# A change to a kernel

A Trainium2 kernel in raw Bass. Each change is traced through the code before it is run; then its result is given, and at the end why.

## The inputs

The reference program's inputs, by name, type and shape:

~~~text
L0_attn_x: float32 [8, 512, 128]
L0_attn_Wq: float32 [128, 128]
L0_attn_Wk: float32 [128, 128]
L0_attn_Wv: float32 [128, 128]
L0_ffn_Wqkv: float32 [6, 128, 3072]
L0_ffn_q_scale: float32 [6, 64]
L0_ffn_k_scale: float32 [6, 64]
L0_ffn_Wo: float32 [6, 1024, 128]
L0_ffn_ln_g: float32 [6, 128]
L0_ffn_ln_b: float32 [6, 128]
L0_ffn_W1: float32 [6, 128, 682]
L0_ffn_b1: float32 [6, 682]
L0_ffn_W2: float32 [6, 341, 128]
L0_ffn_b2: float32 [6, 128]
~~~

## The kernel

This version passes the check below. Parts that the changes do not touch are left out, as marked.

~~~python
from contextlib import ExitStack
import concourse.bass as bass
import numpy as np
from concourse import mybir
ALU = mybir.AluOpType
ACT = mybir.ActivationFunctionType
AX = mybir.AxisListType
F32 = mybir.dt.float32
F16 = mybir.dt.float16
BF16 = mybir.dt.bfloat16
P = 128
B, T, C = 8, 512, 128
NT = T // P
H1 = 16
D1 = C // H1
SLOT = 32
G1 = H1 * SLOT // P
SCALE1 = float(C) ** -0.5
GH = P // SLOT
MAXROW = 3 * D1
MAXES = 2 * NT
QUADS = G1 * NT
AHEAD = (((), (0, 1)), ((2,), (3,)), ((4,), (5,)), ((6,), (7,)))
DEPTH = 6
H, D, WIN = 16, 64, 32
INNER = H * D
QK_SCALE = 8.0
HH = H // 2
HP = HH // 2
NW = P // WIN
UNITS = NT * 2
ITERS = DEPTH * B
FF = C * 4 * 2 // 3
FCH = [min(P, FF - c * P) for c in range(-(-FF // P))]
NF = len(FCH)
PAD = WIN
COLS = PAD + T + 4
EPS = 1e-5
NEG = -1e30
def constants():
# ... lines 41 to 69 left out
    }
def need(eng, sem, value):
    if isinstance(value, int) and value <= 0:
        return
    eng.wait_ge(sem, value)
def build(nc, x, wq1_d, wk1_d, wv1_d, wqkv_d, qs_d, ks_d, wo_d, lng_d, lnb_d, w1_d, b1_d, w2_d, b2_d,
          rot_d, masks_d, ident_d, parts_d, out):
    with ExitStack() as ctx:
        def sb(name, shape, dt=F32):
            return ctx.enter_context(nc.sbuf_tensor(name, shape, dt))
        def sem(name):
            return ctx.enter_context(nc.semaphore(name))
        stream = sb("stream", [P, B * COLS])
        x1 = sb("x1", [P, B * NT, C])
        ident = sb("ident", [P, P])
        identb = sb("identb", [P, P], BF16)
# ... lines 86 to 95 left out
        wv1 = sb("wv1", [P, C])
        xin = sb("xin", [P, NT, C])
        x1t = sb("x1t", [P, T])
        qk1 = sb("qk1", [P, 2, G1, T], F16)
# ... lines 100 to 106 left out
        rl1 = sb("rl1", [P, NT * GH])
        y1 = sb("y1", [P, NT, C])
        bn = sb("bn", [P, NT, 6])
        mv = sb("mv", [P, NT, 2])
        vv1 = sb("vv1", [P, NT])
        rs1 = sb("rs1", [P, NT])
        wqkv = sb("wqkv", [P, 3 * INNER])
        wo = sb("wo", [P, INNER // P, C])
# ... lines 115 to 123 left out
        b2 = sb("b2", [P, DEPTH])
        xs = sb("xs", [P, PAD + T])
        heads_qk = sb("heads_qk", [P, 4 * 2 * HH * D])
        sq, qkn, qkc, qks_ = (heads_qk[:, i * 2 * HH * D:(i + 1) * 2 * HH * D].rearrange("p (h d) -> p h d", d=D)
                              for i in range(4))
        kz = heads_qk[:].bitcast(F16).rearrange("p (g r t) -> p g r t", g=G1, r=GH)
        ss = sb("ss", [P, 2 * HH])
        cl = sb("cl", [P, 2 * HH])
        rn = sb("rn", [P, 2 * HH])
        qkr = sb("qkr", [P, 2 * HH, D])
        qT = sb("qT", [P, HP, P])
        kT = sb("kT", [P, 2 * HP, PAD + T])
        vwin = p1_vwin[:].rearrange("p (a w n) -> p a w n", a=4, w=NW)
        mx = sb("mx", [P, HH])
        sm = sb("sm", [P, HH, 2 * WIN])
        pr = sb("pr", [P, 2, HH, 2 * WIN])
        lsum = sb("lsum", [P, HH])
        rl = sb("rl", [P, HH])
        pT = sb("pT", [P, HP, P])
        on = sb("on", [P, HH, D])
        oT = sb("oT", [P, 2, HP, P])
        fd = sb("fd", [P, T])
        fsq = sb("fsq", [P, T])
        fv = sb("fv", [P, NT])
        frs = sb("frs", [P, NT])
        fdg = sb("fdg", [P, NT, P])
        fxn = sb("fxn", [P, T])
        fxa = sb("fxa", [P, T])
        fg = sb("fg", [P, NF, T])
        fh = sb("fh", [P, NF, T])
        banks = ctx.enter_context(nc.psum_tensor("banks", [P, 8, 512], F32))
        QK, VB, TR, SB_, PO, OB, FB = banks[:, 0:2, :], banks[:, 2, :], banks[:, 3, :], banks[:, 4, :], \
            banks[:, 5, :], banks[:, 6, :], banks[:, 7, :]
        consts_in, params_in, w1nat_in, xin_in, x1_in = sem("consts_in"), sem("params_in"), sem("w1nat_in"), sem("xin_in"), sem("x1_in")
        wqkv_in, wo_in, w1_in, w2_in, qks_in = sem("wqkv_in"), sem("wo_in"), sem("w1_in"), sem("w2_in"), sem("qks_in")
        zeroed, bf_ready = sem("zeroed"), sem("bf_ready")
        wt_done, wt_copied = sem("wt_done"), sem("wt_copied")
        xt1_done, xt1_copied = sem("xt1_done"), sem("xt1_copied")
        pj1_done, hi1_done, lo1_done, kz_done = sem("pj1_done"), sem("hi1_done"), sem("lo1_done"), sem("kz_done")
        v1_done, v1_copied = sem("v1_done"), sem("v1_copied")
        s1_done, mx1_done, neg1_done, mt1_done, qm1_done = (
            sem("s1_done"), sem("mx1_done"), sem("neg1_done"), sem("mt1_done"), sem("qm1_done"))
        st1_done, exp1_done, pv1_done, ot1_copied, on1_done, rl1_done, part1_done = (
            sem("st1_done"), sem("exp1_done"), sem("pv1_done"), sem("ot1_copied"), sem("on1_done"), sem("rl1_done"),
            sem("part1_done"))
        ln1_chain, stats1_done, rs1_done = sem("ln1_chain"), sem("stats1_done"), sem("rs1_done")
        back1_done, stream_in = sem("back1_done"), sem("stream_in")
        xs_done, proj_done, v_done, sq_done, v_copied = sem("xs_done"), sem("proj_done"), sem("v_done"), sem("sq_done"), sem("v_copied")
        red_done, clamp_done, rn_done, norm_qk, cos_done, sin_done, rot_done, tab_done = (
            sem("red_done"), sem("clamp_done"), sem("rn_done"), sem("norm_qk"), sem("cos_done"), sem("sin_done"), sem("rot_done"), sem("tab_done"))
        kt_done, qt_done, kt_copied, qt_copied = sem("kt_done"), sem("qt_done"), sem("kt_copied"), sem("qt_copied")
        s_even, pv_odd, edge_zeroed = sem("s_even"), sem("pv_odd"), sem("edge_zeroed")
        s_done, max_done, sub_done, exp_done = sem("s_done"), sem("max_done"), sem("sub_done"), sem("exp_done")
        pt_done, pt_copied, pv_done, sum_done, rl_done, o_done = (
            sem("pt_done"), sem("pt_copied"), sem("pv_done"), sem("sum_done"), sem("rl_done"), sem("o_done"))
        ot_done, ot_copied, y_done, y_added = sem("ot_done"), sem("ot_copied"), sem("y_done"), sem("y_added")
        mean_done, dev_done, fsq_done, var_done, fv_done, frs_done, dg_done, bc_done, xn_done, xa_done = (
            sem("mean_done"), sem("dev_done"), sem("fsq_done"), sem("var_done"), sem("fv_done"), sem("frs_done"),
            sem("dg_done"), sem("bc_done"), sem("xn_done"), sem("xa_done"))
        gate_done, gelu_done, up_done, h_done, down_done, ff_added = (
            sem("gate_done"), sem("gelu_done"), sem("up_done"), sem("h_done"), sem("down_done"), sem("ff_added"))
        flat_done, back_done, fin_sum, fin_stats, fin_aggr, fin_var, fin_rs, fin_done, stored = (
            sem("flat_done"), sem("back_done"), sem("fin_sum"), sem("fin_stats"), sem("fin_aggr"), sem("fin_var"), sem("fin_rs"), sem("fin_done"), sem("stored"))
        N_CONST = 4
        def plain(eng):
            eng.wait_ge(consts_in, 16 * N_CONST)
        def batch(b, lo, n):
            return bass.ds(b * COLS + lo, n)
        block = ctx.enter_context(nc.Block())
        @block.sync
        def _(sp):
            sp.dma_start(ident[:], ident_d).then_inc(consts_in, 16)
            sp.dma_start(masks[:], masks_d).then_inc(consts_in, 16)
            sp.dma_start(parts[:], parts_d).then_inc(consts_in, 16)
            for i, w in enumerate((wq1_d, wk1_d, wv1_d)):
                sp.dma_start(w1nat[:, i, :], w).then_inc(w1nat_in, 16)
            sp.dma_start(rot[:].rearrange("p a b -> p (a b)"), rot_d).then_inc(consts_in, 16)
            def load_qkv(l):
                sp.dma_start(wqkv[:], wqkv_d[bass.ds(l, 1)].rearrange("a p n -> p (a n)")).then_inc(wqkv_in, 16)
            def load_scales(l):
                sp.dma_start(qks[:, 0:D], qs_d[bass.ds(l, 1), :].broadcast_to([P, D])).then_inc(qks_in, 16)
                sp.dma_start(qks[:, D:2 * D], ks_d[bass.ds(l, 1), :].broadcast_to([P, D])).then_inc(qks_in, 16)
            def load_out(l):
                sp.dma_start(wo[:], wo_d[bass.ds(l, 1)].rearrange("a (t p) n -> p (a t) n", p=P)).then_inc(wo_in, 16)
            def load_ff(l):
                sp.dma_start(w1[:], w1_d[bass.ds(l, 1)].rearrange("a p n -> p (a n)")).then_inc(w1_in, 16)
                for c in range(NF):
                    sp.dma_start(w2[0:FCH[c], c, :],
                                 w2_d[bass.ds(l, 1), c * P:c * P + FCH[c], :].rearrange("a p n -> p (a n)")
                                 ).then_inc(w2_in, 16)
            def load_x(b):
                sp.dma_start(xin[:], x[bass.ds(b, 1)].rearrange("a (t p) c -> p (a t) c", p=P)).then_inc(xin_in, 16)
            load_x(0)
            sp.dma_start(x1[:], x.rearrange("b (t p) c -> p (b t) c", p=P)).then_inc(x1_in, 16)
            load_qkv(0)
            load_scales(0)
            load_out(0)
            load_ff(0)
            for l in range(DEPTH):
                sp.dma_start(lng[:, l:l + 1], lng_d[l, :].rearrange("(p a) -> p a", a=1)).then_inc(params_in, 16)
                sp.dma_start(lnb[:, l:l + 1], lnb_d[l, :].rearrange("(p a) -> p a", a=1)).then_inc(params_in, 16)
                sp.dma_start(b2[:, l:l + 1], b2_d[l, :].rearrange("(p a) -> p a", a=1)).then_inc(params_in, 16)
                for c in range(NF):
                    for dst, at in ((b1a, 0), (b1g, FF)):
                        sp.dma_start(dst[0:FCH[c], c, l:l + 1],
                                     b1_d[l, at + c * P:at + c * P + FCH[c]].rearrange("(p a) -> p a", a=1)
                                     ).then_inc(params_in, 16)
            with sp.Fori(1, B) as b:
                sp.wait_ge(xt1_done, b)
                load_x(b)
            with sp.Fori(1, DEPTH) as l:
                sp.wait_ge(tab_done, l * B)
                load_scales(l)
                sp.wait_ge(v_done, l * (UNITS * B))
                load_qkv(l)
                sp.wait_ge(y_done, l * (UNITS * B))
                load_out(l)
                sp.wait_ge(down_done, l * B)
                load_ff(l)
            with sp.Fori(0, B) as b:
                sp.wait_ge(fin_done, b + 1)
                sp.dma_start(out[bass.ds(b, 1)].rearrange("a (t p) c -> p (a t) c", p=P), y1[:]).then_inc(stored, 16)
            sp.wait_ge(stored, B * 16)
        @block.gpsimd
        def _(pool):
            pool.memset(stream[:], 0.0).then_inc(zeroed, 1)
            pool.memset(kT[:, :, 0:PAD], 0.0).then_inc(zeroed, 1)
            pool.memset(ones[:], 1.0).then_inc(zeroed, 1)
            pool.memset(mean_w[:], 1.0 / C).then_inc(zeroed, 1)
            pool.memset(neghalf[:], -0.5).then_inc(zeroed, 1)
            pool.memset(wq1[:], 0.0).then_inc(zeroed, 1)
            pool.memset(wk1[:], 0.0).then_inc(zeroed, 1)
            pool.memset(v1[:], 0.0).then_inc(zeroed, 1)
            pool.memset(mnat[:], 0.0).then_inc(zeroed, 1)
            pool.wait_ge(zeroed, 9)
            pool.memset(v1[:, :, :, D1:D1 + 1], 1.0).then_inc(zeroed, 1)
            with pool.Fori(0, B) as b:
                pool.wait_ge(ln1_chain, b * 5 + 3)
                pool.tensor_tensor(rs1[:], vv1[:], neghalf[:, 0:NT], ALU.pow).then_inc(rs1_done, 1)
            def step(it, u):
                n = it * UNITS + u
                first = isinstance(it, int) and it == 0
                if u == 0:
                    pool.wait_ge(qks_in, (it // B) * 32 + 32)
                    pool.wait_ge(consts_in, 16 * N_CONST)
                    need(pool, cos_done, n)
                    need(pool, sin_done, n)
                    pool.tensor_tensor(tab[:], rot[:], qks[:].unsqueeze(1).broadcast_to([P, NT * 2, 2 * D]),
                                       ALU.mult).then_inc(tab_done, 1)
                if u == 4 and not first:
                    ff_rstd(it)
                pool.wait_ge(clamp_done, n + 1)
                need(pool, norm_qk, n)
                pool.tensor_tensor(rn[:], cl[:], neghalf[:], ALU.pow).then_inc(rn_done, 1)
                pool.wait_ge(norm_qk, n + 1)
                need(pool, rot_done, n)
                pool.wait_ge(tab_done, it + 1)
                pool.tensor_tensor(qks_.rearrange("p (a h) d -> p a h d", a=2),
                                   qkn.rearrange("p (a h) d -> p a h d", a=2),
                                   tab[:, 2 * (u // 2) + 1, :].rearrange("p (a o d) -> p a o d", a=2, o=1)
                                   .broadcast_to([P, 2, HH, D]),
                                   ALU.mult).then_inc(sin_done, 1)
            def ff_rstd(it):
                pool.wait_ge(fv_done, it)
                pool.tensor_tensor(frs[:], fv[:], neghalf[:, 0:NT], ALU.pow).then_inc(frs_done, 1)
            for u in range(UNITS):
                step(0, u)
            with pool.Fori(1, ITERS) as it:
                for u in range(UNITS):
                    step(it, u)
            ff_rstd(ITERS)
            with pool.Fori(0, B) as b:
                pool.wait_ge(fin_var, b + 1)
                pool.tensor_tensor(rs1[:], vv1[:], neghalf[:, 0:NT], ALU.pow).then_inc(fin_rs, 1)
        @block.scalar
        def _(act):
            act.wait_ge(consts_in, 16 * N_CONST)
            nc.scalar.activation(identb[:], ident[:], ACT.Copy).then_inc(bf_ready, 1)
            nc.scalar.activation(maskb[:], masks[:], ACT.Copy).then_inc(bf_ready, 1)
            nc.scalar.activation(identh[:], ident[:], ACT.Copy).then_inc(bf_ready, 1)
            act.wait_ge(wt_done, 1)
            act.wait_ge(zeroed, 10)
            for i, w in enumerate((wq1, wk1)):
                for r in range(3):
                    nc.scalar.activation(w[:, :, r * D1:(r + 1) * D1],
                                         FB[:, i * C:(i + 1) * C].rearrange("p (h d) -> p h d", d=D1),
                                         ACT.Copy).then_inc(wt_copied, 1)
            nc.scalar.activation(wv1[:], FB[:, 2 * C:3 * C], ACT.Copy).then_inc(wt_copied, 1)
            def turned_input(nb):
                act.wait_ge(xt1_done, nb + 1)
                nc.scalar.activation(x1t[:], banks[:, 0, :], ACT.Copy).then_inc(xt1_copied, 1)
            def high_part(nb, m):
                i, g = m % 2, m // 2
                act.wait_ge(pj1_done, nb * (2 * G1) + m + 1)
                if m == 0:
                    need(act, qm1_done, nb * G1)
                if i:
                    nc.scalar.activation(qk1[:, 1, g, :], banks[:, m % 4, :], ACT.Identity,
                                         bias=parts[:, 2:3]).then_inc(hi1_done, 1)
                else:
                    nc.scalar.activation(qk1[:, 0, g, :], banks[:, m % 4, :], ACT.Copy).then_inc(hi1_done, 1)
            def values1(nb):
                act.wait_ge(v1_done, nb + 1)
                need(act, pv1_done, nb * QUADS)
                nc.scalar.activation(v1[:, :, :, 0:D1], FB.rearrange("p (t h d) -> p t h d", h=H1, d=D1),
                                     ACT.Copy).then_inc(v1_copied, 1)
            def to_stream(b):
                act.wait_ge(back1_done, b + 1)
                nc.scalar.activation(stream[0:64, batch(b, PAD, T)], FB[0:64, :], ACT.Copy).then_inc(stream_in, 1)
                nc.scalar.activation(stream[64:128, batch(b, PAD + 1, T)], FB[64:128, :], ACT.Copy).then_inc(stream_in, 1)
            def attend(b, more):
                def copy_results(g):
                    act.wait_ge(pv1_done, b * QUADS + (g + 1) * NT)
                    need(act, on1_done, b * G1 + g)
                    nc.scalar.activation(ot1[:], banks[:, 6, :], ACT.Copy).then_inc(ot1_copied, 1)
                for q in range(QUADS):
                    g, k = q // NT, q % NT
# ... lines 341 to 363 left out
            attend(0, True)
            with act.Fori(1, B - 1) as b:
                attend(b, True)
            attend(B - 1, False)
            to_stream(B - 1)
            act.wait_ge(params_in, 16 * DEPTH * (3 + 2 * NF))
            def step(it, u, tail=False):
# ... lines 371 to 375 left out
                def values(r):
# ... lines 377 to 379 left out
                    if r == 0:
                        act.wait_ge(v_done, n + 1)
                        need(act, pv_done, n - 3)
                    nc.scalar.activation(slot[low, 0:NW:2, :], even, ACT.Copy)
                    nc.scalar.activation(slot[low, 1:NW:2, :], odd, ACT.Copy)
                    nc.scalar.activation(slot[top, 1:NW:2, :], even, ACT.Copy)
                    last = nc.scalar.activation(slot[top, 2, :], odd[:, 0, :], ACT.Copy)
                    if r == 0:
                        return
                    if u // 2 < NT - 1:
                        need(act, pv_done, n - 1)
                        for q in range(2):
                            last = nc.scalar.activation(vwin[64 * q:64 * q + WIN, (u + 2) % 4, 0, :],
                                                        VB[64 * q:64 * q + WIN, 256:512], ACT.Copy)
                    last.then_inc(v_copied, 1)
                if with_d:
                    act.wait_ge(ot_done, n - 2)
                    need(act, y_done, n - 4)
                    nc.scalar.activation(oT[:, (u - 3) % 2].rearrange("p h t -> p (h t)"), PO, ACT.Copy).then_inc(ot_copied, 1)
                if with_c:
                    act.wait_ge(sub_done, n - 1)
# ... lines 401 to 408 left out
                if with_c:
                    act.wait_ge(pt_done, n - 1)
                    need(act, pv_done, n - 2)
                    nc.scalar.activation(pT[:].rearrange("p h t -> p (h t)"), PO, ACT.Copy).then_inc(pt_copied, 1)
                if with_b:
                    pj, ph = (u - 1) % UNITS // 2, (u - 1) % 2
                    act.wait_ge(kt_done, n)
                    need(act, s_done, n - 1)
                    nc.scalar.activation(kT[:, ph * HP:(ph + 1) * HP, PAD + pj * P:PAD + (pj + 1) * P],
                                         TR.rearrange("p (h t) -> p h t", t=P), ACT.Copy).then_inc(kt_copied, 1)
                if not tail and not first:
                    ff(it, u, 0)
                if with_b:
                    act.wait_ge(qt_done, n)
                    nc.scalar.activation(qT[:].rearrange("p h t -> p (h t)"), TR, ACT.Copy).then_inc(qt_copied, 1)
                if not tail:
                    values(0)
# ... lines 426 to 430 left out
            def ff(it, u, spot):
                l = (it - 1) // B
                if (u, spot) == (3, 1):
                    act.wait_ge(dev_done, it)
                    nc.scalar.activation(fsq[:], fd[:], ACT.Square).then_inc(fsq_done, 1)
                if (u, spot) == (4, 2):
                    act.wait_ge(xn_done, it)
                    nc.scalar.activation(fxa[:], fxn[:], ACT.Identity, scale=lng[:, bass.ds(l, 1)],
                                         bias=lnb[:, bass.ds(l, 1)]).then_inc(xa_done, 1)
                if u == 5:
                    c = spot
                    m = FCH[c]
                    act.wait_ge(gate_done, (it - 1) * NF + c + 1)
                    nc.scalar.activation(fg[0:m, c, :], FB[0:m, :], ACT.Gelu,
                                         bias=b1g[0:m, c, bass.ds(l, 1)]).then_inc(gelu_done, 1)
            for u in range(UNITS):
                step(0, u)
            with act.Fori(1, ITERS) as it:
                for u in range(UNITS):
                    step(it, u)
            for u in range(3):
                step(ITERS, u, tail=True)
            for u in range(3, UNITS):
                for spot in range(3):
                    ff(ITERS, u, spot)
            def finish(b):
                act.wait_ge(ff_added, 2 * ITERS)
                need(act, back_done, b)
                nc.scalar.activation(fd[0:64, :], stream[0:64, batch(b, PAD, T)], ACT.Copy).then_inc(flat_done, 1)
                nc.scalar.activation(fd[64:128, :], stream[64:128, batch(b, PAD + 1, T)], ACT.Copy).then_inc(flat_done, 1)
            finish(0)
            with act.Fori(1, B) as b:
                finish(b)
        @block.vector
        def _(dve):
            dve.wait_ge(consts_in, 16 * N_CONST)
            def low_part(nb, m):
                i, g = m % 2, m // 2
                dve.wait_ge(hi1_done, nb * (2 * G1) + m + 1)
                nc.vector.scalar_tensor_tensor(out=qk1[:, i, g, :], in0=qk1[:, i, g, :], scalar=parts[:, i:i + 1],
                                               in1=banks[:, m % 4, :], op0=ALU.mult, op1=ALU.add).then_inc(lo1_done, 1)
            def single_heads(nb, g):
                dve.wait_ge(lo1_done, nb * (2 * G1) + 2 * g + 2)
                need(dve, st1_done, (nb - 1) * (QUADS * GH) + (g + 1) * (NT * GH))
                for r in range(GH):
                    last = nc.vector.tensor_scalar(kz[:, g, r, :], qk1[:, 1, g, :], parts[:, 3 + r:4 + r], None, ALU.mult)
                last.then_inc(kz_done, 1)
            def maxima(b, g, x):
                i, half = x // 2, x % 2
                h = g * GH + 2 * half
                dve.wait_ge(s1_done, b * (G1 * MAXES) + g * MAXES + x + 1)
                nc.vector.tensor_reduce(mx1[:, i, h:h + 2], banks[:, 2 * half:2 * half + 2, 0:(i + 1) * P], AX.X,
                                        ALU.max).then_inc(mx1_done, 1)
            def place(b, g):
                dve.wait_ge(mx1_done, b * (G1 * MAXES) + (g + 1) * MAXES)
                need(dve, mt1_done, b * G1)
                nc.vector.tensor_scalar(mnat[:, :, g * GH:(g + 1) * GH, MAXROW], mx1[:, :, g * GH:(g + 1) * GH], -1.0,
                                        None, ALU.mult).then_inc(neg1_done, 1)
            def join(b, g):
                dve.wait_ge(mt1_done, b * G1 + g + 1)
                need(dve, st1_done, b * (QUADS * GH) + max(g - 1, 0) * (NT * GH))
                nc.vector.tensor_tensor(qm1[:, g % 2, :], FB.bitcast(F16)[:, 0:T], qk1[:, 0, g, :],
                                        ALU.add).then_inc(qm1_done, 1)
            def divide(b, g):
                dve.wait_ge(on1_done, b * G1 + g + 1)
                if g == 0:
                    need(dve, back1_done, b)
                turned = FB.rearrange("p (t r s) -> p t r s", t=NT, s=SLOT)
                nc.vector.reciprocal(rl1[:].rearrange("p (t r) -> p t r", t=NT), turned[:, :, :, D1]).then_inc(rl1_done, 1)
                dve.wait_ge(rl1_done, b * G1 + g + 1)
                nc.vector.tensor_tensor(y1[:].rearrange("p t (h d) -> p t h d", d=D1)[:, :, g * GH:(g + 1) * GH, :],
                                        turned[:, :, :, 0:D1],
                                        rl1[:].rearrange("p (t r) -> p t r", t=NT).unsqueeze(3).broadcast_to([P, NT, GH, D1]),
                                        ALU.mult).then_inc(part1_done, 1)
            def statistics(b):
# ... lines 506 to 508 left out
                dve.wait_ge(x1_in, 16)
                nc.vector.tensor_tensor(y1[:], y1[:], x1[:, bass.ds(b * NT, NT), :], ALU.add).then_inc(ln1_chain, 1)
                dve.wait_ge(ln1_chain, base + 2)
                for t in range(NT):
                    last = nc.vector.bn_stats(bn[:, t, :], y1[:, t, :])
                last.then_inc(stats1_done, 1)
                plain(dve)
                dve.wait_ge(stats1_done, b + 1)
                for t in range(NT):
                    last = nc.vector.bn_aggr(mv[:, t, :], bn[:, t, :])
                last.then_inc(ln1_chain, 1)
                dve.wait_ge(ln1_chain, base + 3)
                nc.vector.tensor_scalar(vv1[:], mv[:, :, 1], EPS, None, ALU.add).then_inc(ln1_chain, 1)
            def norm(b):
                dve.wait_ge(rs1_done, b + 1)
                for t in range(NT):
                    last = nc.vector.tensor_scalar(y1[:, t, :], y1[:, t, :], mv[:, t, 0:1], rs1[:, t:t + 1],
                                                   ALU.subtract, ALU.mult)
                last.then_inc(ln1_chain, 1)
                dve.wait_ge(ln1_chain, b * 5 + 4)
                nc.vector.tensor_copy(x1[:, bass.ds(b * NT, NT), :], y1[:]).then_inc(ln1_chain, 1)
            def attend(b, more):
                for g in range(G1 - 1):
# ... lines 532 to 565 left out
            attend(0, True)
            with dve.Fori(1, B - 1) as b:
                attend(b, True)
            attend(B - 1, False)
# ... lines 570 to 573 left out
            def shifted_input(b):
                nc.vector.tensor_copy(xs[:], stream[:, batch(b, 0, PAD + T)]).then_inc(xs_done, 1)
            def step(it, u, tail=False):
                n = it * UNITS + u
# ... lines 578 to 625 left out
                if with_c:
                    dve.wait_ge(rl_done, n - 1)
                    dve.wait_ge(pv_done, n - 1)
                    need(dve, ot_done, n - 2)
                    nc.vector.tensor_tensor(on[:], OB.rearrange("p (h d) -> p h d", d=D),
                                            rl[:].unsqueeze(2).broadcast_to([P, HH, D]), ALU.mult).then_inc(o_done, 1)
                if u < 2 and not tail:
# ... lines 633 to 642 left out
                if with_d:
                    bb = (it if u >= 3 else it - 1) % B
                    at = PAD + (u - 3) % UNITS // 2 * P
                    dve.wait_ge(y_done, n - 2)
                    lo, hi = stream[0:64, batch(bb, at, P)], stream[64:128, batch(bb, at + 1, P)]
                    nc.vector.tensor_tensor(lo, TR[0:64, 0:P], lo, ALU.add).then_inc(y_added, 1)
                    nc.vector.tensor_tensor(hi, TR[64:128, 0:P], hi, ALU.add).then_inc(y_added, 1)
                if not first and not tail:
                    ff(it, u, 2)
            def ff(it, u, spot):
                bb, l = (it - 1) % B, (it - 1) // B
                if (u, spot) == (3, 0):
                    dve.wait_ge(mean_done, it)
                    dve.wait_ge(y_added, it * (2 * UNITS))
                    nc.vector.tensor_tensor(fd[:], stream[:, batch(bb, PAD, T)], FB, ALU.subtract).then_inc(dev_done, 1)
                if (u, spot) == (3, 2):
                    dve.wait_ge(var_done, it)
                    nc.vector.tensor_scalar(fv[:], FB[:, 0:NT], EPS, None, ALU.add).then_inc(fv_done, 1)
                if (u, spot) == (4, 0):
                    dve.wait_ge(frs_done, it)
                    nc.vector.tensor_tensor(fdg[:], ident[:].unsqueeze(1).broadcast_to([P, NT, P]),
                                            frs[:].unsqueeze(2).broadcast_to([P, NT, P]), ALU.mult).then_inc(dg_done, 1)
                if (u, spot) == (4, 2):
                    dve.wait_ge(bc_done, it)
                    nc.vector.tensor_tensor(fxn[:], fd[:], FB, ALU.mult).then_inc(xn_done, 1)
                if u == 6:
                    c = spot
                    m = FCH[c]
                    dve.wait_ge(up_done, (it - 1) * NF + c + 1)
                    dve.wait_ge(gelu_done, (it - 1) * NF + c + 1)
                    nc.vector.scalar_tensor_tensor(out=fh[0:m, c, :], in0=FB[0:m, :], scalar=b1a[0:m, c, bass.ds(l, 1)],
                                                   in1=fg[0:m, c, :], op0=ALU.add, op1=ALU.mult).then_inc(h_done, 1)
                if (u, spot) == (7, 0):
                    dve.wait_ge(down_done, it)
                    lo, hi = stream[0:64, batch(bb, PAD, T)], stream[64:128, batch(bb, PAD + 1, T)]
                    nc.vector.scalar_tensor_tensor(out=lo, in0=FB[0:64, :], scalar=b2[0:64, bass.ds(l, 1)], in1=lo,
                                                   op0=ALU.add, op1=ALU.add).then_inc(ff_added, 1)
                    nc.vector.scalar_tensor_tensor(out=hi, in0=FB[64:128, :], scalar=b2[64:128, bass.ds(l, 1)], in1=hi,
                                                   op0=ALU.add, op1=ALU.add).then_inc(ff_added, 1)
            shifted_input(0)
            for u in range(UNITS):
                step(0, u)
            with dve.Fori(1, ITERS) as it:
                for u in range(UNITS):
                    step(it, u)
            for u in range(3):
                step(ITERS, u, tail=True)
            for u in range(3, UNITS):
                for spot in range(3):
                    ff(ITERS, u, spot)
            def finish(b):
                dve.wait_ge(back_done, b + 1)
                need(dve, stored, b * 16)
                nc.vector.tensor_tensor(y1[:], FB.rearrange("p (t c) -> p t c", c=C), x1[:, bass.ds(b * NT, NT), :],
                                        ALU.add).then_inc(fin_sum, 1)
                dve.wait_ge(fin_sum, b + 1)
                for t in range(NT):
                    last = nc.vector.bn_stats(bn[:, t, :], y1[:, t, :])
                last.then_inc(fin_stats, 1)
                plain(dve)
                dve.wait_ge(fin_stats, b + 1)
                for t in range(NT):
                    last = nc.vector.bn_aggr(mv[:, t, :], bn[:, t, :])
                last.then_inc(fin_aggr, 1)
                dve.wait_ge(fin_aggr, b + 1)
                nc.vector.tensor_scalar(vv1[:], mv[:, :, 1], EPS, None, ALU.add).then_inc(fin_var, 1)
                dve.wait_ge(fin_rs, b + 1)
                for t in range(NT):
                    last = nc.vector.tensor_scalar(y1[:, t, :], y1[:, t, :], mv[:, t, 0:1], rs1[:, t:t + 1],
                                                   ALU.subtract, ALU.mult)
                last.then_inc(fin_done, 1)
            finish(0)
            with dve.Fori(1, B) as b:
                finish(b)
        @block.tensor
        def _(pe):
            def turn(dst, src):
                return nc.tensor.transpose(dst, src, ident[:])
            pe.wait_ge(consts_in, 16 * N_CONST)
            pe.wait_ge(w1nat_in, 48)
            for i in range(3):
                last = turn(FB[:, i * C:(i + 1) * C], w1nat[:, i, :])
            last.then_inc(wt_done, 1)
            pe.wait_ge(wt_copied, 7)
            pe.wait_ge(bf_ready, 3)
            def turn_input(nb):
                pe.wait_ge(xin_in, nb * 16 + 16)
                need(pe, mx1_done, nb * (G1 * MAXES))
                for t in range(NT):
                    last = turn(banks[:, 0, t * P:(t + 1) * P], xin[:, t, :])
                last.then_inc(xt1_done, 1)
            def project(nb, m):
                i, g = m % 2, m // 2
                if m == 0:
                    pe.wait_ge(xt1_copied, nb + 1)
                if m >= 4:
                    pe.wait_ge(lo1_done, nb * (2 * G1) + m - 3)
                w = (wq1, wk1)[i]
                nc.tensor.matmul(banks[:, m % 4, :], w[:, g * (P // SLOT):(g + 1) * (P // SLOT), :].rearrange("p h s -> p (h s)"),
                                 x1t[:], start=True, stop=True).then_inc(pj1_done, 1)
            def project_values(nb):
                need(pe, part1_done, nb * G1 - 1)
                for t in range(NT):
                    last = nc.tensor.matmul(FB[:, t * C:(t + 1) * C], x1t[:, t * P:(t + 1) * P], wv1[:], start=True, stop=True)
                last.then_inc(v1_done, 1)
            def scores(b, g, x):
# ... lines 749 to 760 left out
            def turn_maxima(b, g):
# ... lines 762 to 769 left out
                for i in range(NT):
                    last = nc.tensor.transpose(FB.bitcast(F16)[:, i * P:(i + 1) * P],
                                               mnat[:, i, g * GH:(g + 1) * GH, :].rearrange("p r s -> p (r s)"), identh[:])
                last.then_inc(mt1_done, 1)
            def shifted(b, q, r):
                g, k = q // NT, q % NT
                e = (b * QUADS + q) * GH + r
                need(pe, exp1_done, e - 1)
                if k == 0:
                    pe.wait_ge(qm1_done, b * G1 + g + 1)
                nc.tensor.matmul(banks[:, 4 + r % 2, 0:T - k * P], kz[:, g, r, k * P:(k + 1) * P],
                                 qm1[:, g % 2, k * P:T], start=True, stop=False)
                nc.tensor.matmul(banks[:, 4 + r % 2, 0:P], identb[:], maskb[:, 4 * WIN + P:4 * WIN + 2 * P],
                                 start=False, stop=True).then_inc(st1_done, 1)
# ... lines 784 to 796 left out
            def turn_results(b, g, more):
                pe.wait_ge(ot1_copied, b * G1 + g + 1)
                if g + 1 < G1:
                    pe.wait_ge(qm1_done, b * G1 + g + 2)
                elif more:
                    pe.wait_ge(v1_copied, b + 2)
                else:
                    pe.wait_ge(part1_done, b * G1 + g)
                for i in range(NT):
                    last = turn(FB[:, i * P:(i + 1) * P], ot1[:, i * P:(i + 1) * P])
                last.then_inc(on1_done, 1)
            def turn_normed(b):
                pe.wait_ge(ln1_chain, b * 5 + 4)
                pe.wait_ge(part1_done, b * G1 + G1)
                for t in range(NT):
                    last = turn(FB[:, t * P:(t + 1) * P], y1[:, t, :])
                last.then_inc(back1_done, 1)
            def attend(b, more):
# ... lines 815 to 865 left out
            def step(it, u, tail=False):
# ... lines 867 to 874 left out
                def values():
                    need(pe, v_copied, n)
                    for w in range(NW):
                        for r in range(2):
                            at = 64 * r + (WIN if w % 2 == 0 else 0)
                            last = nc.tensor.matmul(VB[at:at + WIN, (w // 2) * 256:(w // 2 + 1) * 256].rearrange("p (h d) -> p h d", d=D),
                                                    xs[:, PAD + j * P + w * WIN:PAD + j * P + (w + 1) * WIN], wv[:, r],
                                                    start=True, stop=True, tile_position=(0, at))
                    last.then_inc(v_done, 1)
                def scores(par):
                    r = 64 * par
                    for h in range(par, HH, 2):
                        for w in range(NW):
                            at = pj * P + w * WIN
                            last = nc.tensor.matmul(SB_[32 * w:32 * w + 32, h * 2 * WIN:(h + 1) * 2 * WIN],
                                                    qT[r:r + 64, h // 2, 32 * w:32 * w + 32],
                                                    kT[r:r + 64, ph * HP + h // 2, at:at + 2 * WIN],
                                                    start=False, stop=True, tile_position=(r, 32 * w),
                                                    skip_group_check=True)
                    return last
                def results(par):
                    r = 64 * par
                    for h in range(par, HH, 2):
                        for w in range(NW):
                            last = nc.tensor.matmul(OB[32 * w:32 * w + 32, h * D:(h + 1) * D],
                                                    pT[r:r + 64, h // 2, 32 * w:32 * w + 32],
                                                    vwin[r:r + 64, (u - 2) % 4, w, h // 2 * D:(h // 2 + 1) * D],
                                                    start=True, stop=True, tile_position=(r, 32 * w))
                    return last
                if with_d:
                    pe.wait_ge(o_done, n - 2)
                    need(pe, pt_copied, n - 2)
                    for h in range(HP):
                        last = turn(PO[:, h * P:(h + 1) * P], on[:, 2 * h:2 * h + 2, :].rearrange("p h d -> p (h d)"))
                    last.then_inc(ot_done, 1)
                if not tail:
# ... lines 911 to 915 left out
                    for i in range(2):
                        last = nc.tensor.matmul(QK[:, i, :], xs[:, PAD + j * P:PAD + (j + 1) * P],
                                                wqkv[:, i * INNER + hf * 512:i * INNER + hf * 512 + 512], start=True, stop=True)
                    last.then_inc(proj_done, 1)
# ... lines 920 to 922 left out
                if with_c:
# ... lines 924 to 927 left out
                    for h in range(HP):
                        last = turn(PO[:, h * P:(h + 1) * P], pr[:, u % 2, 2 * h:2 * h + 2, :].rearrange("p h d -> p (h d)"))
                    last.then_inc(pt_done, 1)
                if with_b:
# ... lines 932 to 939 left out
                    for h in range(HP):
                        last = turn(TR[:, h * P:(h + 1) * P], qkr[:, HH + 2 * h:HH + 2 * h + 2, :].rearrange("p h d -> p (h d)"))
                    last.then_inc(kt_done, 1)
                if with_c:
# ... lines 944 to 949 left out
                if with_b:
                    pe.wait_ge(kt_copied, n)
                    for h in range(HP):
                        last = turn(TR[:, h * P:(h + 1) * P], qkr[:, 2 * h:2 * h + 2, :].rearrange("p h d -> p (h d)"))
                    last.then_inc(qt_done, 1)
                if with_c:
# ... lines 956 to 981 left out
            def ff(it, u, spot):
                bb, l = (it - 1) % B, (it - 1) // B
                if (u, spot) == (3, 0):
                    pe.wait_ge(y_added, it * (2 * UNITS))
                    nc.tensor.matmul(FB, mean_w[:], stream[:, batch(bb, PAD, T)], start=True, stop=True).then_inc(mean_done, 1)
                if (u, spot) == (3, 2):
                    pe.wait_ge(fsq_done, it)
                    for t in range(NT):
                        last = nc.tensor.matmul(FB[:, t:t + 1], fsq[:, t * P:(t + 1) * P], mean_w[:, 0:1], start=True, stop=True)
                    last.then_inc(var_done, 1)
                if (u, spot) == (4, 1):
                    pe.wait_ge(dg_done, it)
                    nc.tensor.matmul(FB, ones[:], fdg[:].rearrange("p t c -> p (t c)"), start=True, stop=True).then_inc(bc_done, 1)
                if u == 5:
                    c = spot
                    m = FCH[c]
                    if c == 0:
                        pe.wait_ge(w1_in, l * 16 + 16)
                        pe.wait_ge(xa_done, it)
                    else:
                        pe.wait_ge(gelu_done, (it - 1) * NF + c)
                    nc.tensor.matmul(FB[0:m, :], w1[:, FF + c * P:FF + c * P + m], fxa[:], start=True, stop=True).then_inc(gate_done, 1)
                if u == 6:
                    c = spot
                    m = FCH[c]
                    if c == 0:
                        pe.wait_ge(gelu_done, it * NF)
                    else:
                        pe.wait_ge(h_done, (it - 1) * NF + c)
                    nc.tensor.matmul(FB[0:m, :], w1[:, c * P:c * P + m], fxa[:], start=True, stop=True).then_inc(up_done, 1)
                if (u, spot) == (7, 0):
                    pe.wait_ge(h_done, it * NF)
                    pe.wait_ge(w2_in, l * (16 * NF) + 16 * NF)
                    for c in range(NF):
                        m = FCH[c]
                        last = nc.tensor.matmul(FB, w2[0:m, c, :], fh[0:m, c, :], start=(c == 0), stop=(c == NF - 1))
                    last.then_inc(down_done, 1)
            for u in range(UNITS):
                step(0, u)
            with pe.Fori(1, ITERS) as it:
                for u in range(UNITS):
                    step(it, u)
            for u in range(3):
                step(ITERS, u, tail=True)
            for u in range(3, UNITS):
                for spot in range(3):
                    ff(ITERS, u, spot)
            def finish(b):
                pe.wait_ge(flat_done, b * 2 + 2)
                need(pe, fin_sum, b)
                for t in range(NT):
                    last = turn(FB[:, t * P:(t + 1) * P], fd[:, t * P:(t + 1) * P])
                last.then_inc(back_done, 1)
            finish(0)
            with pe.Fori(1, B) as b:
                finish(b)
_INS = ['L0_attn_x', 'L0_attn_Wq', 'L0_attn_Wk', 'L0_attn_Wv', 'L0_ffn_Wqkv', 'L0_ffn_q_scale', 'L0_ffn_k_scale',
        'L0_ffn_Wo', 'L0_ffn_ln_g', 'L0_ffn_ln_b', 'L0_ffn_W1', 'L0_ffn_b1', 'L0_ffn_W2', 'L0_ffn_b2']
_CONSTS = ['rot', 'masks', 'ident', 'parts']
def kernel(**inputs):
    import numpy as _np
    import concourse.bacc as _bacc
    from concourse import mybir as _mybir
    from concourse.bass_utils import run_bass_kernel_spmd as _run
    nc = _bacc.Bacc("TRN2", target_bir_lowering=False, num_devices=1)
    arrays, args = {}, []
    consts = constants()
    for name in _INS + _CONSTS:
        a = _np.ascontiguousarray(inputs[name] if name in _INS else consts[name])
        arrays[f"in_{name}_dram"] = a
        args.append(nc.dram_tensor(f"in_{name}_dram", a.shape, _mybir.dt.from_np(a.dtype), kind="ExternalInput").ap())
    args.append(nc.dram_tensor("out_0_dram", (B, T, C), _mybir.dt.float32, kind="ExternalOutput").ap())
    build(nc, *args)
    r = _run(nc, [arrays], core_ids=[0])
    return r.results[0]["out_0_dram"]
~~~

## The check

Each version is built for the chip and then run in the instruction-level simulator with its race detector on. The run must end, and the outputs must be finite and agree with the reference within bounds. A version can fail by a data race, a semaphore race, a deadlock, NaN or inf, wrong values, a read of memory that it has not written, or a refusal by the build. The simulator fills memory that was never written with NaN and refuses most reads of bytes that still belong to an earlier tile.

## Change 1, to the kernel above

~~~diff
--- before.py
+++ after.py
@@ -151,9 +151,11 @@
         fxa = sb("fxa", [P, T])
         fg = sb("fg", [P, NF, T])
         fh = sb("fh", [P, NF, T])
+        ys, flats = (y1, xin), (fd, fsq)
         banks = ctx.enter_context(nc.psum_tensor("banks", [P, 8, 512], F32))
         QK, VB, TR, SB_, PO, OB, FB = banks[:, 0:2, :], banks[:, 2, :], banks[:, 3, :], banks[:, 4, :], \
             banks[:, 5, :], banks[:, 6, :], banks[:, 7, :]
+        turned = (FB, OB)
         consts_in, params_in, w1nat_in, xin_in, x1_in = sem("consts_in"), sem("params_in"), sem("w1nat_in"), sem("xin_in"), sem("x1_in")
         wqkv_in, wo_in, w1_in, w2_in, qks_in = sem("wqkv_in"), sem("wo_in"), sem("w1_in"), sem("w2_in"), sem("qks_in")
         zeroed, bf_ready = sem("zeroed"), sem("bf_ready")
@@ -240,9 +242,11 @@
                 load_out(l)
                 sp.wait_ge(down_done, l * B)
                 load_ff(l)
-            with sp.Fori(0, B) as b:
-                sp.wait_ge(fin_done, b + 1)
-                sp.dma_start(out[bass.ds(b, 1)].rearrange("a (t p) c -> p (a t) c", p=P), y1[:]).then_inc(stored, 16)
+            with sp.Fori(0, B // 2) as pair:
+                for e in range(2):
+                    b = pair * 2 + e
+                    sp.wait_ge(fin_done, b + 1)
+                    sp.dma_start(out[bass.ds(b, 1)].rearrange("a (t p) c -> p (a t) c", p=P), ys[e][:]).then_inc(stored, 16)
             sp.wait_ge(stored, B * 16)
         @block.gpsimd
         def _(pool):
@@ -453,14 +457,16 @@
             for u in range(3, UNITS):
                 for spot in range(3):
                     ff(ITERS, u, spot)
-            def finish(b):
+            def finish(b, e):
                 act.wait_ge(ff_added, 2 * ITERS)
-                need(act, back_done, b)
-                nc.scalar.activation(fd[0:64, :], stream[0:64, batch(b, PAD, T)], ACT.Copy).then_inc(flat_done, 1)
-                nc.scalar.activation(fd[64:128, :], stream[64:128, batch(b, PAD + 1, T)], ACT.Copy).then_inc(flat_done, 1)
-            finish(0)
-            with act.Fori(1, B) as b:
-                finish(b)
+                need(act, back_done, b - 1)
+                nc.scalar.activation(flats[e][0:64, :], stream[0:64, batch(b, PAD, T)], ACT.Copy).then_inc(flat_done, 1)
+                nc.scalar.activation(flats[e][64:128, :], stream[64:128, batch(b, PAD + 1, T)], ACT.Copy).then_inc(flat_done, 1)
+            finish(0, 0)
+            finish(1, 1)
+            with act.Fori(1, B // 2) as pair:
+                finish(pair * 2, 0)
+                finish(pair * 2 + 1, 1)
         @block.vector
         def _(dve):
             dve.wait_ge(consts_in, 16 * N_CONST)
@@ -690,14 +696,15 @@
             for u in range(3, UNITS):
                 for spot in range(3):
                     ff(ITERS, u, spot)
-            def finish(b):
+            def finish(b, e):
+                y = ys[e]
                 dve.wait_ge(back_done, b + 1)
-                need(dve, stored, b * 16)
-                nc.vector.tensor_tensor(y1[:], FB.rearrange("p (t c) -> p t c", c=C), x1[:, bass.ds(b * NT, NT), :],
+                need(dve, stored, (b - 1) * 16)
+                nc.vector.tensor_tensor(y[:], turned[e].rearrange("p (t c) -> p t c", c=C), x1[:, bass.ds(b * NT, NT), :],
                                         ALU.add).then_inc(fin_sum, 1)
                 dve.wait_ge(fin_sum, b + 1)
                 for t in range(NT):
-                    last = nc.vector.bn_stats(bn[:, t, :], y1[:, t, :])
+                    last = nc.vector.bn_stats(bn[:, t, :], y[:, t, :])
                 last.then_inc(fin_stats, 1)
                 plain(dve)
                 dve.wait_ge(fin_stats, b + 1)
@@ -708,12 +715,14 @@
                 nc.vector.tensor_scalar(vv1[:], mv[:, :, 1], EPS, None, ALU.add).then_inc(fin_var, 1)
                 dve.wait_ge(fin_rs, b + 1)
                 for t in range(NT):
-                    last = nc.vector.tensor_scalar(y1[:, t, :], y1[:, t, :], mv[:, t, 0:1], rs1[:, t:t + 1],
+                    last = nc.vector.tensor_scalar(y[:, t, :], y[:, t, :], mv[:, t, 0:1], rs1[:, t:t + 1],
                                                    ALU.subtract, ALU.mult)
                 last.then_inc(fin_done, 1)
-            finish(0)
-            with dve.Fori(1, B) as b:
-                finish(b)
+            finish(0, 0)
+            finish(1, 1)
+            with dve.Fori(1, B // 2) as pair:
+                finish(pair * 2, 0)
+                finish(pair * 2 + 1, 1)
         @block.tensor
         def _(pe):
             def turn(dst, src):
@@ -1026,15 +1035,17 @@
             for u in range(3, UNITS):
                 for spot in range(3):
                     ff(ITERS, u, spot)
-            def finish(b):
+            def finish(b, e):
                 pe.wait_ge(flat_done, b * 2 + 2)
-                need(pe, fin_sum, b)
+                need(pe, fin_sum, b - 1)
                 for t in range(NT):
-                    last = turn(FB[:, t * P:(t + 1) * P], fd[:, t * P:(t + 1) * P])
+                    last = turn(turned[e][:, t * P:(t + 1) * P], flats[e][:, t * P:(t + 1) * P])
                 last.then_inc(back_done, 1)
-            finish(0)
-            with pe.Fori(1, B) as b:
-                finish(b)
+            finish(0, 0)
+            finish(1, 1)
+            with pe.Fori(1, B // 2) as pair:
+                finish(pair * 2, 0)
+                finish(pair * 2 + 1, 1)
 _INS = ['L0_attn_x', 'L0_attn_Wq', 'L0_attn_Wk', 'L0_attn_Wv', 'L0_ffn_Wqkv', 'L0_ffn_q_scale', 'L0_ffn_k_scale',
         'L0_ffn_Wo', 'L0_ffn_ln_g', 'L0_ffn_ln_b', 'L0_ffn_W1', 'L0_ffn_b1', 'L0_ffn_W2', 'L0_ffn_b2']
 _CONSTS = ['rot', 'masks', 'ident', 'parts']
~~~

### Trace

1. The hunks in order.
- Allocation: `ys, flats = (y1, xin), (fd, fsq)` and `turned = (FB, OB)` are aliases of existing tensors and banks 7 and 6.
- Sync: the store loop goes by pairs. Output b leaves from `ys[e]`, with e = b % 2, and still increments `stored`.
- Scalar: `finish(b, e)` writes `flats[e]`. Its wait drops from `back_done` b to b - 1.
- Vector: `finish(b, e)` reads `turned[e]` and writes `ys[e]`. Its wait drops from `stored` b*16 to (b - 1)*16.
- Tensor: `finish(b, e)` reads `flats[e]` and writes `turned[e]`. Its wait drops from `fin_sum` b to b - 1.
- All three compute engines run 0 and 1 unrolled, then pairs 1 to 3, so b covers 0 to 7.

2. Shapes and legality. `xin` is `[P, NT, C]` fp32, like `y1`. `fsq` is `[P, T]` fp32, like `fd`. `OB` is `banks[:, 6, :]`, 512 fp32, one bank like `FB`. A transpose writes 128 columns of PSUM from an SBUF fp32 source, as before. The Vector add has one PSUM input and one SBUF input, all starting at partition 0. Nothing is allocated, so space does not change. `ys`, `flats` and `turned` are bound in `build` before the blocks that use them.

3. Does the pair loop give the right indices? `with sp.Fori(0, B // 2) as pair` gives pair 0 to 3 and b = 0..7. For b = 2 the wait is `fin_done` 3, for b = 7 it is 8. The final `sp.wait_ge(stored, B * 16)` is 128, eight stores. The other engines give b = 2, 3, then 4, 5, then 6, 7. Parity matches e everywhere.

4. Is `xin` free when Vector first writes it at b = 1? Its last load is `load_x(7)`, which PE awaits at `xin_in` 128 in `turn_input(7)` before its transposes. Those complete at `xt1_done` 8. Scalar copies after `xt1_done`, PE projects after `xt1_copied`, and phase 2 follows much later. The Vector write waits for `back_done` 2, which PE increments after all its earlier matmuls; the Trainium skill's TensorE page states that MATMULs complete in program order. Both the load and the reads of `xin` therefore precede it.

5. Is `fsq` free when Scalar writes it at b = 1? Its last reader is the variance matmul at (3, 2), `var_done` 48. Vector passes `dve.wait_ge(var_done, it)` and later increments `ff_added` to 96. Scalar's finish waits for `ff_added` 2*48 = 96. That closes it.

6. Is bank 6 free when PE transposes into it at b = 1? The last `results` writes come from PE itself. Vector's `on` multiply reads `OB` and increments `o_done`, and PE passes `pe.wait_ge(o_done, n - 2)` in `with_d` of the tail. `flat_done` 4 also follows `ff_added` 96, which is later than that read. While PE writes bank 6, Vector can only be reading bank 7 for b = 0. No two engines share a bank there. Transposes overwrite, so stale bits do no harm.

7. Two-slot flow, Scalar to PE. For b = 2, Scalar needs `back_done` 1, meaning the transposes of b = 0 have read `fd`. For b = 3 it needs 2, so `fsq` has been read. For b = 7 it needs 6, covering b = 5. PE waits for `flat_done` 2, 4, 6, up to 16, incremented by Scalar alone in strict FIFO. Both halves of b are inside the count, since the increments come in order.

8. PE to Vector. For b = 2, PE needs `fin_sum` 1: the add for b = 0 has read `FB`. For b = 3 it needs 2: `OB` was read. For b = 7 it needs 6, the add of b = 5. Vector waits for `back_done` b + 1. Each slot closes.

9. The single-buffered helpers `bn`, `mv`, `vv1` and `rs1`. Vector runs finish(b + 1) after the norm of b on its own queue. Pool rewrites `rs1` only at `fin_var` b + 2, an increment from an instruction behind that norm. The add of b + 1 touches the other `ys` slot. These are ordered as before.

10. Stores against Vector's overwrite. The add at b = 2 writes `y1`, which store 0 reads. The wait is `need(dve, stored, (b - 1) * 16)`, that is 16. Which increments can have arrived? Sync issues store 0 after `fin_done` 1 and store 1 after `fin_done` 2. There is no wait on `stored` between them. Vector gave `fin_done` 2 at the end of finish(1), so both stores can be in flight at this wait, and up to 32 increments can arrive while it asks for 16.

11. Can 16 then be met without store 0 complete? Each DMA adds +1 per participating engine as that engine finishes. The Trainium skill's page on DMA says that completion is not FIFO per issuing engine, and that a wait for 16·(k+1) with two DMAs in flight on one semaphore can pass before DMA k has landed, because the later one's early completions fill the count. Here 12 from store 0 and 4 from store 1 meet the wait, and `y1` is overwritten under a reading store.

12. Does another line close it? Vector's other waits in finish(2) are `back_done` 3, `fin_sum`, `consts_in` (in `plain`), `fin_stats`, `fin_aggr` and `fin_rs`. None depends on a store. Sync waits only for `fin_done`. The middle trip b = 4 asks for 48 with four stores issued (64 possible), and b = 7 asks for 96 with 112 possible. Nothing closes it on any trip. Before the change, b*16 was exactly everything issued, so no mixture could satisfy it.

13. Do other waits on DMA semaphores in the printed code have this shape? `qks_in` asks for 32 per layer with both loads counted. `xin_in` has one load outstanding, `w1nat_in` is at its full 48, and `w2_in` at 16*NF per layer. Each asks for everything issued at that time, so the new wait stands alone.

14. Deadlock check. b = 0 and 1 need no stores. b = 2 needs store 0, which needs `fin_done` 1 only. Scalar, PE and Vector each look two behind, so there is no cycle.

15. Weighing. Index, bank and slot reuse all close; the left-out lines do not touch this tail. The remaining fault is the shared `stored` semaphore: from b = 2 the increments of two unordered stores can meet one wait. The overwrite of `y1` under store 0 is its consequence, so a data race is the second possibility. The wait is met first, so the forecast is a semaphore race. A pass is left only if the detector takes stores on one queue as completing in order.

Verdict before the run: it fails with a semaphore race (chance of passing: 12 in 100).

### Result

The version failed with a semaphore race.

~~~text
SemaphoreRace: SP (I-207) increments semaphore 197:stored from 16 to 32 and is not ordered after DVE (I-7413)'s wait for it >= 16, which can be met by SP (I-199) (incremented it to 16) and also by this update: on hardware the wait may pass after either.
~~~

## Trying a fix

Steps 10 and 11 found it. The message's I-199 is the even store and I-207 the odd one, both on `stored`; I-7413 is Vector's lowered wait, `need(dve, stored, (b - 1) * 16)`, for 16. Each `ys` slot needs its own semaphore, awaited at its full count.

~~~diff
--- before.py
+++ after.py
@@ -186,5 +186,5 @@
             sem("gate_done"), sem("gelu_done"), sem("up_done"), sem("h_done"), sem("down_done"), sem("ff_added"))
         flat_done, back_done, fin_sum, fin_stats, fin_aggr, fin_var, fin_rs, fin_done, stored = (
-            sem("flat_done"), sem("back_done"), sem("fin_sum"), sem("fin_stats"), sem("fin_aggr"), sem("fin_var"), sem("fin_rs"), sem("fin_done"), sem("stored"))
+            sem("flat_done"), sem("back_done"), sem("fin_sum"), sem("fin_stats"), sem("fin_aggr"), sem("fin_var"), sem("fin_rs"), sem("fin_done"), (sem("stored_even"), sem("stored_odd")))
         N_CONST = 4
         def plain(eng):
@@ -247,6 +247,7 @@
                     b = pair * 2 + e
                     sp.wait_ge(fin_done, b + 1)
-                    sp.dma_start(out[bass.ds(b, 1)].rearrange("a (t p) c -> p (a t) c", p=P), ys[e][:]).then_inc(stored, 16)
-            sp.wait_ge(stored, B * 16)
+                    sp.dma_start(out[bass.ds(b, 1)].rearrange("a (t p) c -> p (a t) c", p=P), ys[e][:]).then_inc(stored[e], 16)
+            for e in range(2):
+                sp.wait_ge(stored[e], B // 2 * 16)
         @block.gpsimd
         def _(pool):
@@ -700,5 +701,5 @@
                 y = ys[e]
                 dve.wait_ge(back_done, b + 1)
-                need(dve, stored, (b - 1) * 16)
+                need(dve, stored[e], (b - e) * 8)
                 nc.vector.tensor_tensor(y[:], turned[e].rearrange("p (t c) -> p t c", c=C), x1[:, bass.ds(b * NT, NT), :],
                                         ALU.add).then_inc(fin_sum, 1)
~~~

Each slot's wait asks for every store issued on its own semaphore: 16 per earlier pair, and the slot's next store is issued only after `fin_done` from behind that wait. The final waits ask for 64 each. New risks are one more semaphore and the lost wait behind the previous norm; Vector's wait on its own `fin_sum` and Pool's wait on `fin_var` should cover `mv` and `rs1`. A pass is likely. Chance of passing: 87 in 100.

The patched version passed the check.

The run confirms that the patch cures the fault: no race is reported, and the outputs agree with the reference within bounds; the patched version was not run on a chip. Both stores can still be in flight and no part of the change is lost; the price is one more semaphore. The split and the new counts were tested together, so neither is proven alone. The wait behind the previous norm was already lost in change 1; the patch leaves that as it was. A semaphore for each slot is not the only cure: if Sync waited for each store before it issued the next, the increments would be ordered too, but only one store would be in flight at a time. No other printed wait needs mending.

## Why change 1 failed

The rule stands in the Trainium skill's page on DMA: completion is not FIFO per issuing engine, so two DMAs in flight on one semaphore can fill each other's count. A chip is exposed too: increments of both stores can sum to 16 while store 0 still reads `y1`, and the add then overwrites it (not run). Before the change, `b * 16` asked for every increment issued so far.

The trace in hindsight. The forecast was right. Steps 10 to 12 decided it: 16 asked with 32 possible at b = 2, 48 with 64 at b = 4, 96 with 112 at b = 7. All three recount correctly. Step 9's "ordered as before" is too strong: the old wait for `b * 16` also stood behind the previous norm's `fin_done`; now that order rests on Vector's wait on `fin_sum`, whose increment comes from an add behind that norm, and on Pool's wait on `fin_var`, and the check accepts it. Step 6 infers bank 6's last use partly from `step`, some lines of which are left out; the patched version keeps the same bank use and passes. The result settles the doubt in step 15 for this wait: the detector does not take the increments of these two stores on `stored` as coming in order, although both are on one queue.

To carry over. When a wait on a DMA semaphore is relaxed, as when a buffer is doubled, check whether the wait still asks for every increment issued so far. If not, each increment that it does not count must be ordered after the wait or after the increments that it counts. Where neither holds, a semaphore for each slot keeps the transfers in flight together, provided that each wait asks for its semaphore's full count.
